# A change to a kernel

A Trainium2 kernel in Tile. Each change is traced through the code before it is run; then its result is given, and at the end why.

## The inputs

From the reference program:

~~~python
kernel_name = 'mk_adaln_d1_jaxref_r4_47b42b'
~~~

The reference program's inputs, by name, type and shape:

~~~text
L0_attn_input_: float32 [4, 512, 512]
L0_attn_in_proj_w: float32 [3136, 512]
L0_attn_conv1d_weight: float32 [2048, 1, 4]
L0_attn_conv1d_bias: float32 [2048]
L0_attn_z_bias: float32 [1024]
L0_attn_D: float32 [64]
L0_attn_out_proj_w: float32 [512, 1024]
L0_ffn_weight: float32 [512, 512]
L0_ffn_bias: float32 [512]
L0_c: float32 [4, 512]
L0_wmod: float32 [512, 3072]
~~~

## The kernel

This version passes the check below.

~~~python
from contextlib import ExitStack
from functools import partial
import numpy as np
import concourse.bass as bass
import concourse.tile as tile
from concourse import mybir
from concourse._compat import with_exitstack
from concourse.masks import make_identity
F32 = mybir.dt.float32
AF = mybir.ActivationFunctionType
ALU = mybir.AluOpType
AX = mybir.AxisListType
PSUM = bass.MemoryType.PSUM
P = 128
B, L, DM = 4, 512, 512
DI, NS, NG, NH = 1024, 64, 8, 64
HD = DI // NH
HPG = NH // NG
KS = 4
NCONV = DI + 2 * NG * NS
PROJ = NCONV + DI + NH
CH = 128
T = 256
NHALF = B * L // T
HPB = L // T
NK = DM // P
NKI = DI // P
EPS = 1e-5
SERIES = [1.0 / k for k in range(17, 1, -2)]
@with_exitstack
def adaln_mamba_block(
    ctx: ExitStack,
    tc: tile.TileContext,
    x: bass.AP,
    w_inT: bass.AP,
    conv_w: bass.AP,
    conv_b: bass.AP,
    z_b: bass.AP,
    d_skip: bass.AP,
    w_outT: bass.AP,
    ffn_w: bass.AP,
    ffn_b: bass.AP,
    cT: bass.AP,
    w_mod: bass.AP,
    out: bass.AP,
):
    nc = tc.nc
    mm = nc.tensor.matmul
    def bc(ap, n):
        return ap.unsqueeze(2).to_broadcast([ap.shape[0], ap.shape[1], n])
    def bc_mid(ap, n):
        return ap.unsqueeze(1).to_broadcast([ap.shape[0], n, ap.shape[1]])
    keep = ctx.enter_context(tc.tile_pool(name="keep", bufs=1))
    dram = ctx.enter_context(tc.tile_pool(name="dram", bufs=1, space=bass.MemoryType.DRAM))
    ps = ctx.enter_context(tc.tile_pool(name="ps", bufs=5, space=PSUM))
    wk = ctx.enter_context(tc.tile_pool(name="wk", bufs=2))
    xs_of = {}
    def load_x(h, queue=nc.sync):
        tiles = []
        for j in range(2):
            xt = wk.tile([P, DM], F32, tag="xa", name=f"x_{h}_{j}", bufs=3)
            queue.dma_start(xt, x[h * T + j * CH : h * T + (j + 1) * CH, :])
            tiles.append(xt)
        xs_of[h] = tiles
    ct = keep.tile([P, NK, B], F32, name="ct")
    nc.sync.dma_start(ct, cT)
    load_x(0, nc.scalar)
    ident = keep.tile([P, P], F32, name="ident")
    make_identity(nc, ident)
    ones = keep.tile([P, P], F32, name="ones")
    nc.gpsimd.memset(ones, 1.0)
    upto = keep.tile([P, P], F32, name="upto")
    nc.gpsimd.affine_select(
        out=upto, in_=ones, compare_op=ALU.is_ge, fill=0.0, base=0,
        pattern=[[1, P]], channel_multiplier=-1,
    )
    mhalf = keep.tile([P, 2], F32, name="mhalf")
    nc.gpsimd.memset(mhalf, -0.5)
    NXP = 4
    xpads = []
    for i in range(NXP):
        xp = keep.tile([P, 2, 2 * HPG * 2 * HD], F32, name=f"xpad{i}")
        nc.gpsimd.memset(xp, 0.0)
        xpads.append(xp)
    NE = 4
    decays = []
    for i in range(NE):
        et = keep.tile([P, HPG, CH], F32, name=f"decay{i}")
        nc.gpsimd.memset(et[CH // 2 :, :, 0 : CH // 2], 0.0)
        decays.append(et)
    win = keep.tile([P, NK, PROJ], F32, name="win")
    wout = keep.tile([P, NKI, DM], F32, name="wout")
    bwT = keep.tile([P, NK, DM], F32, name="bwT")
    modT = keep.tile([P, 4, NK, B], F32, name="modT")
    gate_d = dram.tile([B, 3, DM], F32, name="gate_d")
    sums_d = dram.tile([NHALF, 2, NH, CH], F32, name="sums_d")
    e_d = dram.tile([NHALF, 2, NH, CH], F32, name="e_d")
    r_d = dram.tile([NHALF, NH, 2, CH], F32, name="r_d")
    w_in_v = w_inT.rearrange("(k p) e -> p k e", p=P)
    def load_win(lo, hi, after=None):
        d = nc.sync.dma_start(win[:, :, lo:hi], w_in_v[:, :, lo:hi])
        if after is not None:
            tc.add_manual_dep(
                d.ins, after, mybir.DependencyInfo(mybir.DependencyClass.Sync, mybir.DependencyReason.DATA)
            )
    wm_v = w_mod.rearrange("(k p) e -> p k e", p=P)
    wms = {}
    def load_wm(t6, tiles):
        for k in range(NK):
            wms[t6, k] = tiles[k]
            last = nc.sync.dma_start(tiles[k], wm_v[:, k, t6 * DM : (t6 + 1) * DM])
        return last.ins.name
    def wm_tiles(t6, tag, bufs):
        return [wk.tile([P, DM], F32, tag=tag, name=f"wm{t6}_{k}", bufs=bufs) for k in range(NK)]
    wm1 = load_wm(1, wm_tiles(1, "z", 6))
    wm0 = load_wm(0, wm_tiles(0, "xs", 4))
    load_win(NCONV + DI, PROJ, wm1)
    load_win(DI, DI + NS * NG // 2, wm1)
    cw = keep.tile([P, NCONV // P, KS], F32, name="cw")
    nc.sync.dma_start(cw, conv_w)
    cb = keep.tile([P, NCONV // P], F32, name="cb")
    nc.sync.dma_start(cb, conv_b)
    zb = keep.tile([P, NKI], F32, name="zb")
    nc.sync.dma_start(zb, z_b)
    dsk = keep.tile([P, 1], F32, name="dsk")
    for c in range(2):
        nc.sync.dma_start(dsk[c * NH : (c + 1) * NH, :], d_skip.unsqueeze(1))
    load_win(DI + NS * NG, NCONV - NS * NG // 2, wm0)
    load_win(0, DI // 2)
    load_win(NCONV, NCONV + DI // 2)
    load_win(DI + NS * NG // 2, DI + NS * NG)
    load_win(NCONV - NS * NG // 2, NCONV)
    load_wm(2, [wout[:, k] for k in range(NK)])
    load_win(DI // 2, DI)
    load_wm(5, [wout[:, NK + k] for k in range(NK)])
    load_win(NCONV + DI // 2, NCONV + DI)
    sc = keep.tile([P, NK, 32], F32, name="sc")
    nc.vector.memset(sc, 0.0)
    ch = keep.tile([P, NK, B], F32, name="ch")
    th0 = keep.tile([P, NK, B], F32, name="th0")
    nc.vector.tensor_scalar(ch, ct, 0.5, None, ALU.mult)
    nc.scalar.activation(th0, ch, AF.Tanh)
    nc.vector.scalar_tensor_tensor(sc[:, :, 0:B], th0, 1.0, ch, ALU.add, ALU.mult)
    sel = keep.tile([P, B], F32, name="sel")
    nc.vector.tensor_add(sel, ident[:, 0:B], ident[:, 32 : 32 + B])
    for k in range(2, NK):
        nc.vector.tensor_add(sel, sel, ident[:, 32 * k : 32 * k + B])
    def scale_small():
        for v in (cw, cb, zb):
            nc.vector.tensor_scalar(v, v, 0.5, None, ALU.mult)
    def first_cols(t6, slot):
        pg = ps.tile([P, DM], F32, tag="mm", name=f"pg{t6}")
        for k in range(NK):
            mm(pg[32 * k : 32 * k + 32, :], sc[:, k, :], wms[t6, k], start=True, stop=True)
        row = wk.tile([P, DM], F32, tag="h2", name=f"row{t6}")
        nc.vector.tensor_copy(row, pg)
        pm = ps.tile([P, NK, B], F32, tag="mm", name=f"pm{t6}")
        for dt in range(NK):
            mm(pm[:, dt, :], row[:, dt * P : (dt + 1) * P], sel, start=True, stop=True)
        nc.vector.tensor_scalar(modT[:, slot], pm, 1.0 if t6 in (1, 4) else 0.0, None, ALU.add)
    def mod_row(t6):
        pg = ps.tile([B, DM], F32, tag="mm", name=f"pg{t6}")
        for k in range(NK):
            mm(pg, sc[:, k, 0:B], wms[t6, k], start=(k == 0), stop=(k == NK - 1))
        return pg
    def mod_cols(t6, slot):
        pg = mod_row(t6)
        row = wk.tile([B, DM], F32, tag="h2", name=f"row{t6}")
        nc.vector.tensor_scalar(row, pg, 1.0 if t6 in (1, 4) else 0.0, None, ALU.add)
        pm = ps.tile([P, NK, B], F32, tag="mm", name=f"pm{t6}")
        for dt in range(NK):
            nc.tensor.transpose(pm[:, dt, :], row[:, dt * P : (dt + 1) * P], ident[:B, :B])
        nc.vector.tensor_copy(modT[:, slot], pm)
    def gate_row(t6, res):
        pg = mod_row(t6)
        g = wk.tile([B, DM], F32, tag="t", name=f"g{t6}", bufs=1)
        sg = wk.tile([B, DM], F32, tag="h2", name=f"sg{t6}")
        ab = wk.tile([B, DM], F32, tag="h2", name=f"ab{t6}")
        nc.vector.tensor_copy(g, pg)
        nc.vector.tensor_scalar(sg, g, 0.0, 2.0, ALU.is_ge, ALU.mult)
        nc.vector.scalar_tensor_tensor(ab, g, -1.0, g, ALU.mult, ALU.max)
        nc.vector.tensor_scalar(ab, ab, 0.25, None, ALU.max)
        nc.vector.scalar_tensor_tensor(res, sg, -1.0, ab, ALU.add, ALU.mult)
    def gates_out():
        grow = wk.tile([B, 3, DM], F32, tag="gates", name="grow", bufs=1)
        brow = wk.tile([B, DM], F32, tag="th", name="brow")
        nc.sync.dma_start(brow, ffn_b.partition_broadcast(B))
        gate_row(2, grow[:, 0, :])
        gate_row(5, grow[:, 1, :])
        nc.vector.tensor_mul(grow[:, 2, :], grow[:, 1, :], brow)
        nc.sync.dma_start(gate_d, grow)
    def late_mod():
        load_wm(4, [bwT[:, k] for k in range(NK)])
        mod_cols(4, 3)
        load_wm(3, [bwT[:, k] for k in range(NK)])
        mod_cols(3, 2)
    def load_wout():
        nc.sync.dma_start(wout, w_outT.rearrange("(k p) e -> p k e", p=P))
    sws = {}
    def signs(o):
        fw = wk.tile([P, DM], F32, tag="h2", name=f"fw{o}")
        nc.sync.dma_start(fw, ffn_w[o * P : (o + 1) * P, :])
        alpha = wk.tile([P, 1], F32, tag="rs1", name=f"alpha{o}")
        nc.vector.tensor_reduce(alpha, fw, AX.X, ALU.add, apply_absolute_value=True)
        nc.vector.tensor_scalar(alpha, alpha, 1.0 / DM, None, ALU.mult)
        sw = wk.tile([P, DM], F32, tag="CB"[o % 2], name=f"sw{o}", bufs=3)
        nc.vector.tensor_scalar(sw, fw, 0.0, 2.0, ALU.is_ge, ALU.mult)
        nc.vector.tensor_scalar(sw, sw, -1.0, alpha, ALU.add, ALU.mult)
        nc.vector.tensor_sub(sw, sw, fw)
        nc.vector.tensor_add(sw, sw, fw)
        sws[o] = sw
    def turned_signs(h, o):
        sw = sws.pop(o)
        pt = ps.tile([P, NK, P], F32, tag="mm", name=f"pbw{o}")
        for i in range(NK):
            nc.tensor.transpose(pt[:, i, :], sw[:, i * P : (i + 1) * P], ident)
        nc.scalar.copy(bwT[:, :, o * P : (o + 1) * P], pt)
    def layer_norm(tiles, name, into=None):
        n = len(tiles)
        st = wk.tile([P, n, 6], F32, tag=f"st{n}", name=f"st_{name}")
        mv = wk.tile([P, n, 2], F32, tag=f"mv{n}", name=f"mv_{name}")
        rs = wk.tile([P, n], F32, tag=f"rs{n}", name=f"rs_{name}")
        for j, t in enumerate(tiles):
            nc.vector.bn_stats(st[:, j, :], t)
            nc.vector.bn_aggr(mv[:, j, :], st[:, j, :])
        nc.vector.tensor_scalar(rs, mv[:, :, 1], EPS, None, ALU.add)
        nc.gpsimd.tensor_tensor(rs, rs, mhalf[:, :n], ALU.pow)
        for j, t in enumerate(tiles):
            nc.vector.tensor_scalar(
                into[j], t, mv[:, j, 0:1], rs[:, j : j + 1], ALU.subtract, ALU.mult
            )
    H = [dict(B={}, C={}, xt={}, xs={}, bt={}, z={}) for _ in range(NHALF)]
    def f_norm(h):
        H[h]["xn"] = xs_of.pop(h)
        layer_norm(H[h]["xn"], f"a{h}", H[h]["xn"])
    def f_hT(h):
        b = h // HPB
        hT = wk.tile([P, NK, KS - 1 + T], F32, tag="hT", name=f"hT_{h}")
        if h % HPB == 0:
            nc.gpsimd.memset(hT[:, :, 0 : KS - 1], 0.0)
        else:
            nc.gpsimd.tensor_copy(hT[:, :, 0 : KS - 1], H[h - 1]["hT"][:, :, T:])
        for d2 in range(NK // 2):
            pt = ps.tile([P, 2, T], F32, tag="mm", name=f"phT_{h}_{d2}")
            for q in range(2):
                dt = 2 * d2 + q
                for j in range(2):
                    nc.tensor.transpose(
                        pt[:, q, j * CH : (j + 1) * CH], H[h]["xn"][j][:, dt * P : (dt + 1) * P], ident
                    )
            for q in range(2):
                dt = 2 * d2 + q
                nc.scalar.activation(
                    hT[:, dt, KS - 1 :], pt[:, q, :], AF.Identity,
                    bias=modT[:, 0, dt, b : b + 1], scale=modT[:, 1, dt, b : b + 1],
                )
        H[h]["hT"] = hT
    def f_dt(h):
        hT = H[h]["hT"]
        def small(tag, bufs=1):
            return wk.tile([P, CH], F32, tag=tag, name=f"{tag}_{h}", bufs=bufs)
        pa = ps.tile([P, CH], F32, tag="mm", name=f"pa_{h}")
        for k in range(NK):
            for c in range(2):
                mm(pa[c * NH : (c + 1) * NH, :], win[:, k, NCONV + DI :],
                   hT[:, k, KS - 1 + c * CH : KS - 1 + (c + 1) * CH], start=(k == 0), stop=(k == NK - 1))
        u, r, q, dt, relu = (small(n) for n in ("du", "dr", "dq", "da", "dl"))
        nc.vector.tensor_scalar(relu, pa, 0.0, None, ALU.max)
        nc.scalar.activation(u, pa, AF.Abs)
        nc.scalar.activation(u, u, AF.Exp, scale=-1.0)
        nc.vector.tensor_scalar(r, u, 2.0, None, ALU.add)
        nc.vector.reciprocal(r, r)
        nc.vector.tensor_mul(u, u, r)
        nc.vector.tensor_mul(q, u, u)
        nc.vector.tensor_scalar(dt, q, SERIES[0], None, ALU.mult)
        for cf in SERIES[1:]:
            nc.vector.scalar_tensor_tensor(dt, dt, cf, q, ALU.add, ALU.mult)
        nc.vector.scalar_tensor_tensor(dt, dt, 1.0, u, ALU.add, ALU.mult)
        nc.vector.scalar_tensor_tensor(dt, dt, 2.0, relu, ALU.mult, ALU.add)
        up = relu
        nc.vector.tensor_tensor_scan(up, ones, dt, 0.0, ALU.mult, ALU.add)
        sh = small("sh", 2)
        nc.vector.tensor_scalar(sh, up, up[:, CH // 2 - 1 : CH // 2], None, ALU.subtract)
        nc.sync.dma_start(sums_d[h].rearrange("c h s -> (c h) s"), sh)
        es = small("es", 2)
        nc.scalar.activation(es, up, AF.Exp, scale=-1.0)
        nc.sync.dma_start(e_d[h].rearrange("c h s -> (c h) s"), es)
        ntot = wk.tile([P, 1], F32, tag="ntot", name=f"ntot_{h}", bufs=1)
        nc.vector.tensor_scalar(ntot, up[:, CH - 1 : CH], -1.0, None, ALU.mult)
        ed = u
        nc.scalar.activation(ed, up, AF.Exp, bias=ntot)
        dg = q
        nc.vector.tensor_scalar(dg, ident, es[:, CH - 1 : CH], None, ALU.mult)
        nc.vector.reciprocal(r, dt)
        nc.vector.tensor_scalar(r, r, dsk, None, ALU.mult)
        for c in range(2):
            nc.sync.dma_start(r_d[h, :, c, :], r[c * NH : (c + 1) * NH, :])
        H[h].update(turn=(sh, ed, dg))
    def f_turned_sums(h):
        sh, ed, dg = H[h].pop("turn")
        pn = ps.tile([P, 2 * P + NH], F32, tag="mm", name=f"pn_{h}")
        nc.tensor.transpose(pn[:, 0:P], sh, ident)
        nc.tensor.transpose(pn[:, P : 2 * P], ed, ident)
        for r in range(2):
            mm(pn[r * NS : (r + 1) * NS, 2 * P :], ones[:, 0:NS],
               dg.rearrange("p (j r h) -> p j r h", r=2, h=HPG)[:, :, r, :], start=True, stop=True)
        st = wk.tile([P, 2 * P + NH], F32, tag="st", name=f"st_{h}")
        nc.scalar.copy(st, pn)
        H[h].update(
            st=st[:, 0:P], ed=st[:, P : 2 * P], dec=st[:, 2 * P :].rearrange("p (j h) -> p j h", h=HPG)
        )
    def proj(pm, h, col, lo):
        for k in range(NK):
            last = mm(pm, win[:, k, col : col + P], H[h]["hT"][:, k, lo:], start=(k == 0), stop=(k == NK - 1))
        return last.ins
    def conv_pair(h, t0, name, dst=None):
        u = wk.tile([P, 2, T], F32, tag="u", name=f"u_{name}_{h}", bufs=4)
        for j in range(2):
            t = t0 + j
            pm = ps.tile([P, KS - 1 + T], F32, tag="mm", name=f"pp_{name}{j}_{h}")
            H[h]["last"] = proj(pm, h, t * P, 0)
            nc.scalar.activation(
                u[:, j, :], pm[:, KS - 1 :], AF.Identity, bias=cb[:, t : t + 1], scale=cw[:, t, KS - 1 : KS]
            )
            for k in range(KS - 1):
                nc.vector.scalar_tensor_tensor(
                    u[:, j, :], pm[:, k : k + T], cw[:, t, k : k + 1], u[:, j, :], ALU.mult, ALU.add
                )
        th = wk.tile([P, 2, T], F32, tag="th", name=f"th_{name}_{h}")
        nc.scalar.activation(th, u, AF.Tanh)
        nc.vector.scalar_tensor_tensor(u if dst is None else dst, th, 1.0, u, ALU.add, ALU.mult)
        return u
    def to_tokens(src, name):
        pt = ps.tile([P, 2, 2, P], F32, tag="mm", name=f"pt_{name}")
        for c in range(2):
            for j in range(2):
                nc.tensor.transpose(pt[:, c, j, :], src[:, j, c * CH : (c + 1) * CH], ident)
        return pt
    def f_B(h, q):
        t = wk.tile([P, 2, T], F32, tag="B", name=f"B_{h}_{q}", bufs=3)
        conv_pair(h, DI // P + 2 * q, f"B{q}", t)
        H[h]["B"][q] = t
    def f_C(h, q):
        t = wk.tile([P, 2, T], F32, tag="C", name=f"C_{h}_{q}", bufs=3)
        conv_pair(h, (DI + NG * NS) // P + 2 * q, f"C{q}", t)
        H[h]["C"][q] = t
    def f_Bt(h, q):
        pt = to_tokens(H[h]["B"][q], f"bt_{h}_{q}")
        dst = wk.tile([P, 2, 2, P], F32, tag="bt", name=f"bt_{h}_{q}", bufs=3)
        nc.scalar.copy(dst, pt)
        H[h]["bt"][q] = dst
    def f_x(h, j):
        H[h]["xc", j] = conv_pair(h, 2 * j, f"x{j}")
    def f_xt(h, j):
        xc = H[h].pop(("xc", j))
        pt = to_tokens(xc, f"xt_{h}_{j}")
        xp = xpads[(4 * h + j) % NXP]
        nc.scalar.copy(
            xp.rearrange("p c (i q e) -> p (c i) q e", q=4, e=HD)[:, :, 0:4:3, :],
            pt.rearrange("p c j (i q e) -> p (c j i) q e", q=2, e=HD),
        )
        H[h]["xt"][j] = xp
        rr = wk.tile([P, 2, T], F32, tag="rr", name=f"rr_{h}_{j}")
        for r in range(2):
            lo = (2 * j + r) * HPG
            nc.sync.dma_start(
                rr[:, r, :],
                r_d[h, lo : lo + HPG].rearrange("h c s -> h (c s)").unsqueeze(1).to_broadcast([HPG, HD, T]),
            )
        xs = wk.tile([P, 2, T], F32, tag="xs", name=f"xs_{h}_{j}", bufs=4)
        nc.gpsimd.tensor_tensor(xs, xc, rr, ALU.mult)
        H[h]["xs"][j] = xs
    def f_z(h, j):
        pm = ps.tile([P, 2, T], F32, tag="mm", name=f"pp_z{j}_{h}")
        for q in range(2):
            H[h]["last"] = proj(pm[:, q, :], h, NCONV + (2 * j + q) * P, KS - 1)
        u = wk.tile([P, 2, T], F32, tag="u", name=f"uz_{h}_{j}", bufs=4)
        for q in range(2):
            nc.scalar.activation(
                u[:, q, :], pm[:, q, :], AF.Identity, bias=zb[:, 2 * j + q : 2 * j + q + 1], scale=0.5
            )
        th = wk.tile([P, 2, T], F32, tag="th", name=f"thz_{h}_{j}")
        nc.scalar.activation(th, u, AF.Tanh)
        z = wk.tile([P, 2, T], F32, tag="z", name=f"z_{h}_{j}", bufs=6)
        nc.vector.scalar_tensor_tensor(z, th, 1.0, u, ALU.add, ALU.mult)
        H[h]["z"][j] = z
    NP = NG // 2
    HPP = 2 * HPG
    states = {}
    U0, U1, G = {}, {}, {}
    n_decay = [0]
    def is_first(h, c):
        return h % HPB == 0 and c == 0
    def stage0(h, c, gp):
        n = f"{h}_{c}_{gp}"
        ets = []
        for r in range(2):
            et = decays[n_decay[0] % NE]
            n_decay[0] += 1
            lo = (2 * gp + r) * HPG
            src = sums_d[h, c, lo : lo + HPG, :]
            mid_z = CH // 2
            nc.sync.dma_start(
                et[0:mid_z].rearrange("p h s -> p (h s)"),
                src.rearrange("h s -> (h s)").partition_broadcast(mid_z),
            )
            nc.sync.dma_start(et[mid_z:, :, mid_z:], src[:, mid_z:].partition_broadcast(mid_z))
            ets.append(et)
        e = None
        if not is_first(h, c):
            e = wk.tile([P, 2, CH], F32, tag="e", name=f"e_{n}")
            for r in range(2):
                lo = (2 * gp + r) * HPG
                nc.sync.dma_start(
                    e[:, r, :],
                    e_d[h, c, lo : lo + HPG, :].unsqueeze(1).to_broadcast([HPG, HD, CH]),
                )
        U0[h, c, gp] = (ets, e)
    def glued(products):
        first = products[0]()
        with tc.issue_after(first.ins), tc.high_priority(offset=1000):
            for product in products[1:]:
                product()
    def by_rows(gy, slot, h, c, gp, stationary):
        return [
            partial(
                mm, gy[:, r, slot, :], stationary[part],
                H[h]["C"][gp // 2][part, gp % 2, c * CH : (c + 1) * CH], start=True, stop=True,
            )
            for r, part in enumerate((slice(0, NS), slice(NS, P)))
        ]
    def burst(old, new):
        gy = ps.tile([P, 2, 4, CH], F32, tag="gy", bufs=1, name="gy_" + "_".join(map(str, old or new)))
        products = []
        if old is not None:
            h, c, gp = old
            k = (h % HPB) * 2 + c
            if k > 0:
                products += by_rows(gy, 1, h, c, gp, states[h // HPB, k][:, gp, :])
                G[old, 1] = gy
        if new is not None:
            h, c, gp = new
            products += by_rows(gy, 0, h, c, gp, H[h]["B"][gp // 2][:, gp % 2, c * CH : (c + 1) * CH])
            G[new, 0] = gy
        glued(products)
    def stage1(h, c, gp):
        n = f"{h}_{c}_{gp}"
        ets, e = U0.pop((h, c, gp))
        gm = wk.tile([P, 2, CH], F32, tag="gm", name=f"gm_{n}", bufs=3)
        nc.vector.tensor_mul(gm, G.pop(((h, c, gp), 0))[:, :, 0, :], bc_mid(upto, 2))
        hd0 = c * NH + gp * HPP
        for r in range(2):
            for i in range(HPG):
                hd = hd0 + r * HPG + i
                nc.scalar.activation(
                    ets[r][:, i, :], ets[r][:, i, :], AF.Exp, bias=H[h]["st"][:, hd : hd + 1], scale=-1.0
                )
            nc.vector.scalar_tensor_tensor(
                ets[r], ets[r], 1.0, bc_mid(gm[:, r, :], HPG), ALU.min, ALU.mult
            )
        U1[h, c, gp] = (ets, e)
    def stage2(h, c, gp):
        n = f"{h}_{c}_{gp}"
        k = (h % HPB) * 2 + c
        b = h // HPB
        ets, e = U1.pop((h, c, gp))
        hd0 = c * NH + gp * HPP
        xp = H[h]["xt"][gp][:, c, :]
        xg = xp.rearrange("p (j q e) -> p j q e", q=4, e=HD)[:, :, 0:4:3, :]
        def by_head(v):
            return v.rearrange("p (j q) -> p j q", q=2).unsqueeze(3).to_broadcast([P, HPG, 2, HD])
        py = ps.tile([P, 2, CH], F32, tag="y", bufs=1, name=f"py_{n}")
        for r in range(2):
            glued([
                partial(
                    mm, py[32 * j : 32 * j + 32, r, :],
                    xp[:, r * 2 * P + 32 * (2 * j + q) : r * 2 * P + 32 * (2 * j + q) + 32],
                    ets[r][:, 2 * j + q, :], start=(q == 0), stop=(q == 1),
                )
                for q in range(2) for j in range(HPG // 2)
            ])
        cs = slice(c * CH, (c + 1) * CH)
        zg = H[h]["z"][gp][:, :, cs]
        xs = H[h]["xs"][gp][:, :, cs]
        t = wk.tile([P, 2, CH], F32, tag="gm", name=f"yt_{n}", bufs=3)
        ew = nc.vector if h == NHALF - 1 and c == 1 else nc.gpsimd
        if k > 0:
            nc.vector.tensor_mul(t, G.pop(((h, c, gp), 1))[:, :, 1, :], e)
            nc.vector.tensor_add(t, py, t)
            ew.tensor_add(t, t, xs)
        else:
            nc.vector.tensor_add(t, py, xs)
        ew.tensor_mul(zg, t, zg)
        if k < HPB * 2 - 1:
            if gp == 0:
                states[b, k + 1] = wk.tile([P, NP, P], F32, tag="S", name=f"S_{b}_{k + 1}")
            new = states[b, k + 1][:, gp, :]
            xd = wk.tile([P, HPG, 2, HD], F32, tag="xd", name=f"xd_{n}")
            nc.gpsimd.tensor_tensor(xd, xg, by_head(H[h]["ed"][:, hd0 : hd0 + HPP]), ALU.mult)
            xd2 = xd.rearrange("p j q e -> p (j q e)")
            pst = ps.tile([P, P], F32, tag="mm", name=f"pst_{n}")
            bt = H[h]["bt"][gp // 2][:, c, gp % 2, :]
            for r in range(2):
                mm(pst[r * NS : (r + 1) * NS, :], bt[:, r * NS : (r + 1) * NS], xd2[:, r * P : (r + 1) * P],
                   start=True, stop=True)
            if k == 0:
                nc.vector.tensor_copy(new, pst)
            else:
                nc.gpsimd.tensor_tensor(
                    new.rearrange("p (h e) -> p h e", e=HD),
                    states[b, k][:, gp, :].rearrange("p (h e) -> p h e", e=HD),
                    bc(H[h]["dec"][:, c * NP + gp, :], HD), ALU.mult,
                )
                nc.vector.tensor_add(new, new, pst)
    gates = {}
    def load_gates(b):
        gt = wk.tile([P, 3, DM], F32, tag="gates", name=f"gates_{b}", bufs=1)
        nc.sync.dma_start(gt, gate_d[b].partition_broadcast(P))
        gates[b] = gt
    tails = {}
    def load_res(h, c):
        xr = wk.tile([P, DM], F32, tag="xa", name=f"xr_{h}_{c}", bufs=3)
        nc.sync.dma_start(xr, x[h * T + c * CH : h * T + (c + 1) * CH, :])
        tails[h, c] = xr
    def tail1(h, c):
        b = h // HPB
        x2 = tails[h, c]
        po = ps.tile([P, DM], F32, tag="mm", name=f"po_{h}_{c}")
        for g in range(NKI):
            mm(po, H[h]["z"][g // 2][:, g % 2, c * CH : (c + 1) * CH], wout[:, g, :],
               start=(g == 0), stop=(g == NKI - 1))
        t = wk.tile([P, DM], F32, tag="t", name=f"t_{h}_{c}", bufs=1)
        nc.vector.tensor_mul(t, po, gates[b][:, 0, :])
        nc.vector.tensor_add(x2, x2, t)
        layer_norm([x2], f"f{h}_{c}", [t])
        nc.gpsimd.tensor_add(x2, x2, gates[b][:, 2, :])
        tails[h, c] = (x2, t)
    def tail2(h, c):
        b = h // HPB
        x2, xn = tails[h, c]
        pt = ps.tile([P, NK, CH], F32, tag="mm", name=f"ph2_{h}_{c}")
        h2 = wk.tile([P, NK, CH], F32, tag="h2", name=f"h2_{h}_{c}")
        for dt in range(NK):
            nc.tensor.transpose(pt[:, dt, :], xn[:, dt * P : (dt + 1) * P], ident)
        for dt in range(NK):
            nc.scalar.activation(
                h2[:, dt, :], pt[:, dt, :], AF.Identity,
                bias=modT[:, 2, dt, b : b + 1], scale=modT[:, 3, dt, b : b + 1],
            )
        tails[h, c] = (x2, h2)
    def tail3(h, c):
        b = h // HPB
        x2, h2 = tails.pop((h, c))
        pf = ps.tile([P, DM], F32, tag="mm", name=f"pf_{h}_{c}")
        for k in range(NK):
            mm(pf, h2[:, k, :], bwT[:, k, :], start=(k == 0), stop=(k == NK - 1))
        o = wk.tile([P, DM], F32, tag="h2", name=f"o_{h}_{c}")
        nc.vector.tensor_mul(o, pf, gates[b][:, 1, :])
        nc.vector.tensor_add(o, o, x2)
        nc.sync.dma_start(out[h * T + c * CH : h * T + (c + 1) * CH, :], o)
    def behind(h, f, *args):
        with tc.issue_after(H[h]["last"]):
            f(h, *args)
    FRONT = [
        (1, load_x, ()), (2, f_norm, ()), (3, f_hT, ()), (3, f_dt, ()),
        (4, f_B, (0,)), (4, f_C, (0,)), (5, f_x, (0,)), (5, f_x, (1,)), (5, behind, (f_turned_sums,)), (5, behind, (f_Bt, 0)),
        (6, f_B, (1,)), (6, behind, (f_xt, 0)), (6, f_C, (1,)), (6, behind, (f_xt, 1)),
        (7, f_x, (2,)), (7, behind, (f_Bt, 1)), (7, f_x, (3,)),
        (8, f_z, (0,)), (8, behind, (f_xt, 2)), (8, f_z, (1,)), (8, behind, (f_xt, 3)),
        (9, f_z, (2,)), (10, f_z, (3,)),
    ]
    def first_mod(h):
        first_cols(1, 1)
        first_cols(0, 0)
        scale_small()
    FIRST = [
        (-1, first_mod, ()), (-1, f_norm, ()), (-1, f_hT, ()), (-1, f_dt, ()), (-1, f_B, (0,)), (-1, f_C, (0,)), (-1, f_x, (0,)),
        (-1, f_turned_sums, ()), (-1, f_Bt, (0,)), (-1, f_x, (1,)), (-1, behind, (f_xt, 0)),
        (-1, f_z, (0,)), (-1, behind, (f_xt, 1)),
        (0, f_B, (1,)), (0, f_C, (1,)), (0, f_z, (1,)), (0, behind, (f_Bt, 1)),
        (1, f_x, (2,)), (1, f_x, (3,)), (1, f_z, (2,)), (1, behind, (f_xt, 2)),
        (2, f_z, (3,)), (2, behind, (f_xt, 3)),
    ]
    SECOND = [
        (0, load_x, ()), (1, f_norm, ()), (2, f_hT, ()), (2, f_dt, ()), (2, f_B, (0,)), (3, f_C, (0,)), (3, f_x, (0,)),
        (4, f_x, (1,)), (4, behind, (f_turned_sums,)), (4, behind, (f_Bt, 0)),
        (5, f_B, (1,)), (5, behind, (f_xt, 0)),
    ]
    SECOND += FRONT[FRONT.index((6, f_C, (1,))) :]
    NU = 2 * NP
    steps = {}
    def at(step, f, *args):
        steps.setdefault(step, []).append((f, args))
    for h in range(NHALF):
        for step, f, args in (FIRST, SECOND)[h] if h < 2 else FRONT:
            at(max(0, h - 1) * NU + step, f, h, *args)
        if h % HPB == 0:
            at(h * NU + 3, load_gates, h // HPB)
        if h == 0:
            at(0, gates_out)
            at(1, late_mod)
            at(1, load_wout)
            for o in range(NK):
                at(o // 2, signs, o)
                at(o // 2 + 1, behind, 0, turned_signs, o)
    for h in range(NHALF):
        for c in range(2):
            end = h * NU + (c + 1) * NP
            at(end - 1, load_res, h, c)
            at(end, tail1, h, c)
            at(end + 1, tail2, h, c)
            at(end + 2, tail3, h, c)
    units = [(h, c, gp) for h in range(NHALF) for c in range(2) for gp in range(NP)]
    for step in range(-1, max(steps) + 1):
        for f, args in steps.get(step, []):
            f(*args)
        new = units[step + 2 : step + 3] if step >= 0 else units[0:2]
        if step < 0:
            for unit in new:
                burst(None, unit)
                stage0(*unit)
                stage1(*unit)
        elif step < len(units):
            if new or not is_first(*units[step][:2]):
                burst(units[step], new[0] if new else None)
            stage2(*units[step])
            for unit in new:
                stage0(*unit)
                stage1(*unit)
_OUT = ((B, L, DM), np.float32)
def kernel(
    L0_attn_input_, L0_attn_in_proj_w, L0_attn_conv1d_weight, L0_attn_conv1d_bias, L0_attn_z_bias,
    L0_attn_D, L0_attn_out_proj_w, L0_ffn_weight, L0_ffn_bias, L0_c, L0_wmod,
):
    import concourse.bacc as bacc
    from concourse.bass_utils import run_bass_kernel_spmd
    def cols(v):
        v = np.asarray(v)
        v = v.reshape(v.shape[0] // P, P, *v.shape[1:])
        return np.ascontiguousarray(v.swapaxes(0, 1))
    ins = {
        "x": np.ascontiguousarray(np.asarray(L0_attn_input_).reshape(B * L, DM)),
        "w_inT": np.ascontiguousarray(np.asarray(L0_attn_in_proj_w).T),
        "conv_w": cols(np.asarray(L0_attn_conv1d_weight).reshape(NCONV, KS)),
        "conv_b": cols(L0_attn_conv1d_bias),
        "z_b": cols(L0_attn_z_bias),
        "d_skip": np.ascontiguousarray(L0_attn_D),
        "w_outT": np.ascontiguousarray(np.asarray(L0_attn_out_proj_w).T),
        "ffn_w": np.ascontiguousarray(L0_ffn_weight),
        "ffn_b": np.ascontiguousarray(L0_ffn_bias),
        "cT": cols(np.asarray(L0_c).T),
        "w_mod": np.ascontiguousarray(L0_wmod),
    }
    nc = bacc.Bacc("TRN2", target_bir_lowering=False, num_devices=1)
    aps = [
        nc.dram_tensor(f"in_{k}", v.shape, mybir.dt.from_np(v.dtype), kind="ExternalInput").ap()
        for k, v in ins.items()
    ]
    shape, dtype = _OUT
    res = nc.dram_tensor("res", (B * L, DM), mybir.dt.from_np(np.dtype(dtype)), kind="ExternalOutput").ap()
    with tile.TileContext(nc) as tc:
        adaln_mamba_block(tc, *aps, res)
    r = run_bass_kernel_spmd(nc, [{f"in_{k}": v for k, v in ins.items()}], core_ids=[0])
    return r.results[0]["res"].reshape(shape)
~~~

## The check

Each version is built for the chip and then run in the instruction-level simulator with its race detector on. The run must end, and the outputs must be finite and agree with the reference within bounds. A version can fail by a data race, a semaphore race, a deadlock, NaN or inf, wrong values, a read of memory that it has not written, or a refusal by the build. The simulator fills memory that was never written with NaN and refuses most reads of bytes that still belong to an earlier tile. Tile gives a tile its slot at its first write; tiles of one tag take their slots in the order in which the code first writes them, while other ready work may be reordered; a deadlock over slots is found when the kernel is built.

## Change 1, to the kernel above

~~~diff
--- before.py
+++ after.py
@@ -391,21 +391,39 @@
     n_decay = [0]
     def is_first(h, c):
         return h % HPB == 0 and c == 0
-    def stage0(h, c, gp):
-        n = f"{h}_{c}_{gp}"
-        ets = []
-        for r in range(2):
-            et = decays[n_decay[0] % NE]
-            n_decay[0] += 1
+    def load_sums(h, c, gp, ets):
+        for r, et in enumerate(ets):
             lo = (2 * gp + r) * HPG
             src = sums_d[h, c, lo : lo + HPG, :]
             mid_z = CH // 2
-            nc.sync.dma_start(
-                et[0:mid_z].rearrange("p h s -> p (h s)"),
-                src.rearrange("h s -> (h s)").partition_broadcast(mid_z),
-            )
+            nc.sync.dma_start(et[0:mid_z], src.partition_broadcast(mid_z))
             nc.sync.dma_start(et[mid_z:, :, mid_z:], src[:, mid_z:].partition_broadcast(mid_z))
-            ets.append(et)
+    def exps(h, c, gp, ets):
+        hd0 = c * NH + gp * HPP
+        for r in range(2):
+            for i in range(HPG):
+                hd = hd0 + r * HPG + i
+                nc.scalar.activation(
+                    ets[r][:, i, :], ets[r][:, i, :], AF.Exp, bias=H[h]["st"][:, hd : hd + 1], scale=-1.0
+                )
+    def own_decays():
+        n_decay[0] += 2
+        return [decays[(n_decay[0] - 2 + r) % NE] for r in range(2)]
+    wfree = [
+        win[:, k, lo : lo + HPG * CH].rearrange("p (h s) -> p h s", s=CH) for lo in (DI, 0) for k in range(NK)
+    ]
+    AHEAD = {}
+    def ahead(h, c, gp, n=None):
+        ets = own_decays() if n is None else wfree[2 * n : 2 * n + 2]
+        load_sums(h, c, gp, ets)
+        exps(h, c, gp, ets)
+        AHEAD[h, c, gp] = ets
+    def stage0(h, c, gp):
+        n = f"{h}_{c}_{gp}"
+        ets = AHEAD.get((h, c, gp))
+        if ets is None:
+            ets = own_decays()
+            load_sums(h, c, gp, ets)
         e = None
         if not is_first(h, c):
             e = wk.tile([P, 2, CH], F32, tag="e", name=f"e_{n}")
@@ -448,13 +466,9 @@
         ets, e = U0.pop((h, c, gp))
         gm = wk.tile([P, 2, CH], F32, tag="gm", name=f"gm_{n}", bufs=3)
         nc.vector.tensor_mul(gm, G.pop(((h, c, gp), 0))[:, :, 0, :], bc_mid(upto, 2))
-        hd0 = c * NH + gp * HPP
+        if (h, c, gp) not in AHEAD:
+            exps(h, c, gp, ets)
         for r in range(2):
-            for i in range(HPG):
-                hd = hd0 + r * HPG + i
-                nc.scalar.activation(
-                    ets[r][:, i, :], ets[r][:, i, :], AF.Exp, bias=H[h]["st"][:, hd : hd + 1], scale=-1.0
-                )
             nc.vector.scalar_tensor_tensor(
                 ets[r], ets[r], 1.0, bc_mid(gm[:, r, :], HPG), ALU.min, ALU.mult
             )
@@ -486,8 +500,12 @@
         ew = nc.vector if h == NHALF - 1 and c == 1 else nc.gpsimd
         if k > 0:
             nc.vector.tensor_mul(t, G.pop(((h, c, gp), 1))[:, :, 1, :], e)
-            nc.vector.tensor_add(t, py, t)
-            ew.tensor_add(t, t, xs)
+            if ew is nc.vector:
+                ew.tensor_add(t, t, xs)
+                ew.tensor_add(t, py, t)
+            else:
+                nc.vector.tensor_add(t, py, t)
+                ew.tensor_add(t, t, xs)
         else:
             nc.vector.tensor_add(t, py, xs)
         ew.tensor_mul(zg, t, zg)
@@ -527,14 +545,17 @@
         x2 = tails[h, c]
         po = ps.tile([P, DM], F32, tag="mm", name=f"po_{h}_{c}")
         for g in range(NKI):
-            mm(po, H[h]["z"][g // 2][:, g % 2, c * CH : (c + 1) * CH], wout[:, g, :],
-               start=(g == 0), stop=(g == NKI - 1))
+            last_po = mm(po, H[h]["z"][g // 2][:, g % 2, c * CH : (c + 1) * CH], wout[:, g, :],
+                         start=(g == 0), stop=(g == NKI - 1))
         t = wk.tile([P, DM], F32, tag="t", name=f"t_{h}_{c}", bufs=1)
         nc.vector.tensor_mul(t, po, gates[b][:, 0, :])
         nc.vector.tensor_add(x2, x2, t)
         layer_norm([x2], f"f{h}_{c}", [t])
         nc.gpsimd.tensor_add(x2, x2, gates[b][:, 2, :])
         tails[h, c] = (x2, t)
+        if (h, c) == (NHALF - 1, 1):
+            with tc.issue_after(last_po.ins):
+                tail3(h, 0)
     def tail2(h, c):
         b = h // HPB
         x2, xn = tails[h, c]
@@ -551,13 +572,17 @@
     def tail3(h, c):
         b = h // HPB
         x2, h2 = tails.pop((h, c))
-        pf = ps.tile([P, DM], F32, tag="mm", name=f"pf_{h}_{c}")
-        for k in range(NK):
-            mm(pf, h2[:, k, :], bwT[:, k, :], start=(k == 0), stop=(k == NK - 1))
-        o = wk.tile([P, DM], F32, tag="h2", name=f"o_{h}_{c}")
-        nc.vector.tensor_mul(o, pf, gates[b][:, 1, :])
-        nc.vector.tensor_add(o, o, x2)
-        nc.sync.dma_start(out[h * T + c * CH : h * T + (c + 1) * CH, :], o)
+        parts = 2 if (h, c) == (NHALF - 1, 1) else 1
+        n = DM // parts
+        for i in range(parts):
+            pf = ps.tile([P, n], F32, tag="mm", name=f"pf{i}_{h}_{c}")
+            cols = slice(i * n, (i + 1) * n)
+            for k in range(NK):
+                mm(pf, h2[:, k, :], bwT[:, k, cols], start=(k == 0), stop=(k == NK - 1))
+            o = wk.tile([P, n], F32, tag="h2", name=f"o{i}_{h}_{c}")
+            nc.vector.tensor_mul(o, pf, gates[b][:, 1, cols])
+            nc.vector.tensor_add(o, o, x2[:, cols])
+            nc.sync.dma_start(out[h * T + c * CH : h * T + (c + 1) * CH, cols], o)
     def behind(h, f, *args):
         with tc.issue_after(H[h]["last"]):
             f(h, *args)
@@ -609,7 +634,12 @@
             at(end - 1, load_res, h, c)
             at(end, tail1, h, c)
             at(end + 1, tail2, h, c)
-            at(end + 2, tail3, h, c)
+            if (h, c) != (NHALF - 1, 0):
+                at(end + 2, tail3, h, c)
+    POST = {}
+    h = NHALF - 1
+    for u, (step, *free) in enumerate(((-2,), (-1,), (-1, 0), (0, 1), (0, 2), (1, 3), (1,), (2,))):
+        POST.setdefault(h * NU + step, []).append((h, u // NP, u % NP, *free))
     units = [(h, c, gp) for h in range(NHALF) for c in range(2) for gp in range(NP)]
     for step in range(-1, max(steps) + 1):
         for f, args in steps.get(step, []):
@@ -624,6 +654,8 @@
             if new or not is_first(*units[step][:2]):
                 burst(units[step], new[0] if new else None)
             stage2(*units[step])
+            for unit in POST.get(step, []):
+                ahead(*unit)
             for unit in new:
                 stage0(*unit)
                 stage1(*unit)
~~~

### Trace

1. The diff, in order.
   - `load_sums`, `exps` and `own_decays` split out of stage0/stage1. The first DMA now writes `et[0:mid_z]` in 3-D form.
   - `wfree`: eight [128, 8, 128] views inside `win`. `AHEAD` and `ahead` fill and exponentiate a tile early.
   - stage0 takes tiles from `AHEAD`; stage1 skips `exps` for those units.
   - stage2: for the last chunk, `xs` is added before `py`.
   - tail1 calls `tail3(h, 0)` for (7,1) under `issue_after(last_po.ins)`.
   - tail3 splits (7,1) into two 256-column parts (tags "mm" and "h2").
   - The step table drops tail3(7,0). `POST` schedules eight `ahead` calls after stage2.

2. Constants. NHALF = 2048/256 = 8, HPB = 2, HPG = 64/8 = 8, HD = 16, NP = 4, NU = 8, giving 64 units, with index h*8 + c*4 + gp. `HPP`, used in `exps`, is bound just above `n_decay`. stage1 loses `hd0`, and its only remaining code no longer names it.

3. DMA shapes. `src` is [8, 128]. `src.partition_broadcast(64)` gives [64, 8, 128], and `et[0:64]` is [64, 8, 128]; the elements pair as in the flat form. The second DMA is unchanged: [64, 8, 64] on both sides. A `wfree` view is 1024 contiguous columns split into 8 by 128, so its shape equals that of a decay tile, and its partitions come from dim 0 alone. Shapes close.

4. POST by hand with h = 7, h*NU = 56.
   - Step 54: (7,0,0), own.
   - Step 55: (7,0,1), own; (7,0,2), n=0.
   - Step 56: (7,0,3), n=1; (7,1,0), n=2.
   - Step 57: (7,1,1), n=3; (7,1,2), own.
   - Step 58: (7,1,3), own.

   `new` at step s is unit s+2: step 54 handles unit 56 = (7,0,0), with `ahead` just before stage0 in the same step. Step 55 handles 57, step 56 handles 58, and so on to step 61 for unit 63. Every unit of h=7 is in `AHEAD` before its stage0, so each is loaded and exponentiated exactly once.

5. Are own decay tiles still held by an earlier unit? Unit 55 leaves n_decay = 112. Unit 56 gets indices 0,1, last used by unit 54, whose stage2 is traced at the head of step 54. Unit 57 gets 2,3, last used by unit 55, whose stage2 ran in step 55. Unit 62 at step 57 gets 0,1, last read by unit 56's stage2 at step 56. Unit 63 at step 58 gets 2,3, last read by stage2 of unit 57 at step 57. Each overwrite is traced after its last reader, so Tile draws the wait.

6. Are `win` columns overwritten while still needed? `wfree[0:4]` covers columns 1024..2047 (B and C) for k = 0..3; `wfree[4:8]` covers 0..1023 (x). FRONT for h=7 counts its steps from 48. `f_B` and `f_C` with q=1 are at 54, and `f_x` 2 and 3 at 55. The first B/C overwrite comes after stage2 at step 55, the k=2,3 rows at 56, and the x columns at 56 and 57. All are traced later than the last `proj` on those columns. `f_z` runs until step 58 but reads columns 2048..3071, and dt reads from 3072; neither meets a view. No half follows 7. The write-after-read waits on TensorE belong to Tile's tracking of the one tile `win`. No live weight is lost.

7. What lies in the block no DMA writes, partitions 64..127 and s 0..63? `decays` had zeros there by memset; `wfree` holds projection weights. Does that leak? `exps` gives exp(st − w) there. stage1 then does `ets[r], ets[r], 1.0, ..., ALU.min, ALU.mult`: min with 1, times `gm`. `gm` is the product with `upto`, whose affine value is s − p ≥ 0; with p ≥ 64 and s ≤ 63 this fails, so `gm` is 0. The weights are finite, loaded by `load_win` for every column, so min(exp, 1) lies in [0, 1] and the product is 0. The exponent differs from the decay case, exp(st − 0), only by a small weight, so no new overflow of note appears. The bytes are written, not NaN. stage2's matmuls therefore see zeros there.

8. Are the inputs of an early `exps` ready? `H[7]["st"]` is set by `f_turned_sums` at step 53, and `sums_d[7]` is written in `f_dt` at step 51; the first `ahead` is at 54. Tag "st" has two slots and no half 8 competes. Order on ScalarE: `exps` waits on a DMA that waits on earlier-traced matmuls, and `ahead` allocates no pool slot, so no wait cycle arises.

9. stage2 reorder: t = G·e, then + xs, then + py, all on VectorE; the final add has one PSUM input. Rounding changes only in the last bits.

10. Moved tail3(7,0). `tails[7,0]` becomes (x2, t) at 60 and (x2, h2) at 61; tail1(7,1) runs at 64 and pops it there. Its removal from step 62 means no second pop. Tag "xa" with 3 slots: xr_7_0 (step 59) and xr_7_1 (63), two live. Tag "t" with 1 slot: t_7_0 is last read by the transposes at 61, before t_7_1. Tag "h2" with 2 slots: h2_7_0, o0_7_0 (64), h2_7_1 (65) taking h2_7_0's slot after pf0_7_0's matmuls. None of those readers needs a later h2 tile. The `issue_after` edge points from po's last matmul to later matmuls, so it runs forward.

11. Split tail3(7,1). o0_7_1 can take o0_7_0's slot after its store. o1_7_1 is first written after pf1, by which time h2_7_1's readers are all traced; that release, or o0's store, frees a slot. No cycle. pf parts are 256 fp32 each in a bank of its own, k = 0..3 with start on the first, and the flags form a proper group. `out` columns 0:256 and 256:512 together cover the row, and `gates[3]`, loaded at step 51, is not replaced. Space does not grow, since o is smaller than the tag's maximum.

12. Weighing. No fault was met. The riskiest access is the use of `win` as decay storage: its overwrite is closed by `f_x` 3 at step 55 against the x views at 56, and its stale weight block is closed by `ALU.min, ALU.mult` with a `gm` masked by `upto`. The forecast is that the version builds, runs to the end and agrees with the reference.

Verdict before the run: it passes the check (chance of passing: 90 in 100).

### Result

The version passed the check. It also gave the right result on a Trainium2 chip.

## Why change 1 passed

A near version produced NaN or inf:

~~~text
NonfiniteError: st_f6_1_7234 has 172 nonfinite elements, 22.395833333333336%
~~~

From that version to this one:

~~~diff
--- before.py
+++ after.py
@@ -546,6 +546,6 @@
         po = ps.tile([P, DM], F32, tag="mm", name=f"po_{h}_{c}")
         for g in range(NKI):
-            mm(po, H[h]["z"][g // 2][:, g % 2, c * CH : (c + 1) * CH], wout[:, g, :],
-               start=(g == 0), stop=(g == NKI - 1))
+            last_po = mm(po, H[h]["z"][g // 2][:, g % 2, c * CH : (c + 1) * CH], wout[:, g, :],
+                         start=(g == 0), stop=(g == NKI - 1))
         t = wk.tile([P, DM], F32, tag="t", name=f"t_{h}_{c}", bufs=1)
         nc.vector.tensor_mul(t, po, gates[b][:, 0, :])
@@ -554,4 +554,7 @@
         nc.gpsimd.tensor_add(x2, x2, gates[b][:, 2, :])
         tails[h, c] = (x2, t)
+        if (h, c) == (NHALF - 1, 1):
+            with tc.issue_after(last_po.ins):
+                tail3(h, 0)
     def tail2(h, c):
         b = h // HPB
@@ -632,8 +635,10 @@
             at(end, tail1, h, c)
             at(end + 1, tail2, h, c)
-            at(end + (4 if (h, c) == (NHALF - 1, 0) else 2), tail3, h, c)
+            if (h, c) != (NHALF - 1, 0):
+                at(end + 2, tail3, h, c)
+    POST = {}
     h = NHALF - 1
     for u, (step, *free) in enumerate(((-2,), (-1,), (-1, 0), (0, 1), (0, 2), (1, 3), (1,), (2,))):
-        at(h * NU + step, ahead, h, u // NP, u % NP, *free)
+        POST.setdefault(h * NU + step, []).append((h, u // NP, u % NP, *free))
     units = [(h, c, gp) for h in range(NHALF) for c in range(2) for gp in range(NP)]
     for step in range(-1, max(steps) + 1):
@@ -650,4 +655,6 @@
                 burst(units[step], new[0] if new else None)
             stage2(*units[step])
+            for unit in POST.get(step, []):
+                ahead(*unit)
             for unit in new:
                 stage0(*unit)
~~~

The weakest place is reuse of the four `decays` tiles. Unit 54, (6,1,2), holds tiles 0 and 1, and unit 55, (6,1,3), tiles 2 and 3. `ahead` for (7,0,0) at step 54 takes 0 and 1; for (7,0,1) at step 55 it takes 2 and 3. `for unit in POST.get(step, []):` stands after `stage2(*units[step])`, so each old product is read by its matmuls before the new load is traced, and Tile orders the load behind that read.

The near version put the same calls in the table with `at(h * NU + step, ahead, ...)`. That table runs before `burst` and `stage2`, so `load_sums` and `exps` overwrote units 54 and 55 just before their `stage2`. The matmuls then read raw exponentials, without the `ALU.min` and the `gm` mask. The message names `st_f6_1`, the layer-norm statistics of `tail1(6, 1)`, whose output projection reads the `z` tiles that those two units wrote, along with those of (6,1,0) and (6,1,1). Unmasked exponentials are the likely source of the non-finite values.

Tile orders an access traced later behind an earlier one to the same bytes when either of them writes, so trace order decides which data a reused tile holds.

The trace in hindsight. Step 5 decided it: own tiles are refilled only after their last `stage2`. One detail there is false: "whose stage2 is traced at the head of step 54". The head of a step is the `steps` list, followed by `burst`, and only then `stage2`; `POST` follows that. The near version failed by calling `ahead` at that head. The other counts checked hold: 112 draws before unit 56, tiles 0,1 and 2,3 for units 62 and 63, last `f_x` at 55, `f_z` until 58. Step 12 named the `win` reuse as the riskiest access, but the message points at the `decays` reuse. The pass settles the doubts on `win` weights, the tail tags and the split output.

To carry over. When work is moved ahead into tiles reused by rotation, find the last reader of each tile and check that the refill is traced after it, including the order of calls inside one step.
